# A change to a kernel

A Trainium2 kernel in raw Bass. Each change is traced through the code before it is run; then its result is given, and at the end why.

## The inputs

From the reference program:

~~~python
kernel_name = 'mk_adaln_d1_jaxref_r8_43ea11'
~~~

The reference program's inputs, by name, type and shape:

~~~text
L0_attn_x: float32 [4, 512, 256]
L0_attn_wq: float32 [256, 256]
L0_attn_wk: float32 [256, 64]
L0_attn_wv: float32 [256, 64]
L0_attn_wo: float32 [256, 256]
L0_ffn_gate_w: float32 [16, 256]
L0_ffn_expert_up_w: float32 [16, 352, 256]
L0_ffn_expert_down_w: float32 [16, 256, 176]
L0_ffn_shared_up_w: float32 [704, 256]
L0_ffn_shared_down_w: float32 [256, 352]
L0_c: float32 [4, 256]
L0_wmod: float32 [256, 1536]
~~~

## The kernel

This version passes the check below. Parts that the changes do not touch are left out, as marked.

~~~python
from contextlib import ExitStack
import numpy as np
import concourse.bass as bass
from concourse import mybir
P = 128
ALU = mybir.AluOpType
ACT = mybir.ActivationFunctionType
AX = mybir.AxisListType
F32 = mybir.dt.float32
I32 = mybir.dt.int32
U32 = mybir.dt.uint32
BF16 = mybir.dt.bfloat16
B, T, D = 4, 512, 256
NH, NKV, HD = 32, 8, 8
REP = NH // NKV
DC = D // P
QT = T // P
NT = B * QT
GH = NKV // 2
HH = NH // 2
E, I = 16, 176
G, TOPG, TOPK = 4, 2, 4
I1 = I - P
SCHUNKS = (P, P, 2 * I - 2 * P)
PARTS = 3
PR = PARTS * PARTS * HD
KR = 96
EPS = 1e-5
NEG = -1e30
REGION = B * T + P
TILES = B * T * TOPK // P + E - 1
ROW = D + 1 + E
DUMMY = E * REGION
ARENA = 40448
SCALE = float(HD) ** -0.5
S_UNITS = [2, 4, 8, 8]
E_UNITS = [GH * (q + 1) for q in range(QT)]
SA, CA, GA, SB, CB, GB = (DC * n for n in range(6))
def adaln_block(nc, x, wq, wk, wv, wo, gate_t, up_t, down_t, shared_up_t, shared_down_t, c_t, wmod, out):
    q_parts = nc.dram_tensor("q_parts", (B, 2, PARTS, PARTS, HD, HH, T), BF16, kind="Internal").ap()
    k_parts = nc.dram_tensor("k_parts", (B, 2, PARTS, PARTS, HD, GH, T), BF16, kind="Internal").ap()
    x_rows = nc.dram_tensor("x_rows", (DUMMY + P, ROW), F32, kind="Internal").ap()
    y_sum = [nc.dram_tensor(f"y_sum{i}", (B * T + P, D), F32, kind="Internal").ap() for i in range(2)]
    y_parts = nc.dram_tensor("y_parts", (2, 2, GH, REP, HD, T), F32, kind="Internal").ap()
    with ExitStack() as ctx:
        def sb(name, shape, dt=F32):
            return ctx.enter_context(nc.sbuf_tensor(name, shape, dt))
        def sem(name):
            return ctx.enter_context(nc.semaphore(name))
        bank = ctx.enter_context(nc.psum_tensor("bank", [P, 8, 512], F32))
# ... lines 51 to 53 left out
        earlier = sb("earlier", [P, E, E], BF16)
# ... lines 55 to 58 left out
        X = sb("X", [P, NT, D])
# ... lines 60 to 67 left out
        def region(start):
            place = [start]
            def take(*dims, dt=F32):
                n = int(np.prod(dims))
                words = n // 2 if dt == BF16 else n
                piece = arena[:, place[0]:place[0] + words]
                place[0] += words
                assert place[0] <= arena.shape[1]
                if dt != F32:
                    piece = piece.bitcast(dt)
                names = "abcd"[:len(dims)]
                return piece.rearrange(f"p ({' '.join(names)}) -> p {' '.join(names)}", **dict(zip(names, dims)))
# ... lines 80 to 82 left out
        Q = [take(QT, HH, P, dt=BF16) for s in range(2)]
        K = [take(GH, T, dt=BF16) for s in range(2)]
        K0 = [take(GH, T, dt=BF16) for s in range(2)]
        V = take(NT, NKV, 32)
        Vc = [take(QT, GH, 32) for s in range(2)]
        O = [take(REP, T) for s in range(2)]
        Yp = [take(T) for k in range(2)]
        Y = [take(T) for s in range(2)]
# ... lines 91 to 151 left out
        def at(t, i):
            if isinstance(i, int):
                return t[i]
            a, *rest = "abcdefgh"[:len(t.shape) - 1]
            rest = " ".join(rest)
            return t[bass.ds(i, 1)].rearrange(f"o {a} {rest} -> (o {a}) {rest}")
        names = """norm2 y_mm added ws_up_in norm_st norm_mv centred inverse_sd w_in wm_in wg_in cleared_q c_in wo_in const_done silu_c sc_bcast mod_done mod_used gate_mm gate_used v_ones
            ln_stats ln_sdev xn_ready tr_done h_ready qkv_done qkv_high v_done res1 mid_done res2 low_done
            q_out qkv_free
# ... lines 161 to 163 left out
            p_ready zero_done h2_ready numbered gate_in wu_in wd_in wd_zero ws_in filled sh_up sh_silu sh_a sh_down ys_ready
            ys_out0 ys_out1 y_zero subtracted sel_ready pos_done pos_used routed run_done table rows_out pad_out
            cleared tx_done xT_ready up_done silu_done a_ready ta_done aT_ready dn_done yo_ready extra scat0 scat1
            fin out_done""".split()
# ... lines 168 to 170 left out
        def credit():
            given[0] += 1
            return credits[:, given[0]:given[0] + 1]
        chained = [0]
        def link(eng, ins):
            chained[0] += 1
            ins.then_inc(s["chain"], 1)
            eng.wait_ge(s["chain"], chained[0])
# ... lines 179 to 201 left out
        STORES = 4 * PARTS
        def load_q(sp, b, h, q):
            sp.dma_start(Q[h][0:PR, q, :, :],
                         at(q_parts, b)[h].rearrange("j n d h t -> (j n d) h t")[:, :, q * P:q * P + P]
                         ).then_inc(q_in[h][q], 16)
        def load_k(sp, b, h, to, signal):
            sp.dma_start(to[h][0:PR, :, :], at(k_parts, b)[h].rearrange("n j d g t -> (n j d) g t")).then_inc(signal, 16)
# ... lines 209 to 211 left out
                def load_x(b):
                    sp.dma_start(X[:, b * QT:b * QT + QT, :], x[b].rearrange("(t p) d -> p t d", p=P)).then_inc(x_in[b], 16)
# ... lines 214 to 250 left out
                def step(ins):
                    n[0] += 1
                    ins.then_inc(s["pchain"], 1)
                    gp.wait_ge(s["pchain"], n[0])
                def low(b):
                    mid, low_ = parts[b % 2][:, :, 1, :], parts[b % 2][:, :, 2, :]
                    gp.wait_ge(s["mid_done"], 2 * b + 2)
                    nc.gpsimd.tensor_tensor(low_[:, 0:2], res[:, 0:2, :], mid[:, 0:2], ALU.subtract)
                    nc.gpsimd.tensor_tensor(low_[0:64, 2], res[0:64, 2, :], mid[0:64, 2],
                                            ALU.subtract).then_inc(s["low_done"], 1)
# ... lines 261 to 291 left out
                def deviation(b):
                    act.wait_ge(s["ln_stats"], b + 1)
                    nc.scalar.activation(ln_sd[:, :], ln_mv[:, :, 1], ACT.Sqrt,
                                         bias=eps[:, :]).then_inc(s["ln_sdev"], 1)
                def modulate(b):
                    act.wait_ge(s["tr_done"], b + 1)
                    for c in range(DC):
                        nc.scalar.activation(hT[:, c, :], bank[:, c, :], ACT.Identity, bias=mod[:, SA + c, b:b + 1],
                                             scale=mod[:, CA + c, b:b + 1]).then_inc(s["h_ready"], 1)
# ... lines 301 to 339 left out
                def norm(b):
                    dve.wait_ge(x_in[b], 16)
                    layer_norm(dve, b, lambda i: xn[:, i, :], turned=b)
# ... lines 343 to 364 left out
                def turn(b):
                    pe.wait_ge(s["xn_ready"], b + 1)
                    if b > 0:
                        pe.wait_ge(s["h_ready"], DC * b)
                    for c in range(DC):
                        for i in range(QT):
                            last = nc.tensor.transpose(bank[:, c, i * P:i * P + P], xn[:, i, c * P:c * P + P], ident[:, :])
                    last.then_inc(s["tr_done"], 1)
# ... lines 373 to 415 left out
        E_END = [sum(E_UNITS[:q + 1]) for q in range(QT)]
        E_TOT, S_TOT = sum(E_UNITS), sum(S_UNITS)
        S_AT = {(q, g): sum(S_UNITS[:q]) + (g // 2 if q == 0 else g * S_UNITS[q] // GH) for q in range(QT) for g in range(GH)}
        E_AT = {(q, g): sum(E_UNITS[:q]) + g * E_UNITS[q] // GH for q in range(QT) for g in range(GH)}
        MISC, OBANK = 7, 6
        TURNS, WO_USES = 4, 2
        def misc_base(b, h):
            return 3 if first(b, h) else 3 + (2 * TURNS + WO_USES) * b - (0 if h else WO_USES) + TURNS * h
        def first(b, h):
            return isinstance(b, int) and (b, h) == (0, 0)
        def turn_use(b, h, q):
            return misc_base(b, h) + (0 if q == QT - 1 else q + 1)
        def project_use(b, g):
            return misc_base(b, 0) + TURNS + g - 2
# ... lines 430 to 433 left out
        def s_units(q, g):
            return g % 2 if q == 0 else S_UNITS[q] // GH
        def s_heads(q, g, k):
            return (g - 1) * REP if q == 0 else g * REP + 2 * k * s_banks(q)[0]
        def s_banks(q):
            return {0: 4, 1: 2, 2: 1, 3: 1}[q], (q + 1) * P
        def prev(b, h):
            return (b, 0) if h else (b - 1, 1)
        def fetch_values(sp, b, h):
            sp.wait_ge(s["y_ready"], 2 * b + h + 1)
            sp.wait_ge(y_out[h], 16 + 128 * b + 128)
            sp.nop(nofuse=True)
            for k in range(2):
                sp.dma_start(Yp[k][:, :], y_parts[h, k].rearrange("g r d t -> (g r d) t")).then_inc(y_in[h], 16)
        def invert(dve, b, h, q):
            dve.wait_ge(y_in[h], 32 * b + 32)
            nc.vector.reciprocal(Yp[1][:, q * P:q * P + P], Yp[1][:, q * P:q * P + P]).then_inc(s["inverted"], 1)
        def normalise(dve, b, h):
            dve.wait_ge(s["inverted"], 4 * (2 * b + h) + 4)
            nc.vector.tensor_tensor(Y[h][:, :], Yp[0][:, :], Yp[1][:, :], ALU.mult).then_inc(s["y_ready"], 1)
        def turn_banks(b):
            return ((0, 1), 2) if b == 0 else ((3, 4), 5) if b == 1 else ((7, 6), 7)
        def turn(pe, b):
            (k0, k1), _ = turn_banks(b)
            pe.wait_ge(s["norm2"], b + 1)
            if b == B - 1:
                pe.wait_ge(s["ys_ready"], 2)
            for c, k in enumerate((k0, k1)):
                for i in range(QT):
                    last = nc.tensor.transpose(bank[:, k, i * P:i * P + P],
                                               rows[:, b * QT + i, c * P:c * P + P], ident[:, :])
            last.then_inc(s["tr_done"], 1)
        def out_of_psum_turned(act, b):
            act.wait_ge(s["tr_done"], B + b + 1)
            for c, k in enumerate(turn_banks(b)[0]):
                nc.scalar.activation(h2T[:, c, b * T:b * T + T], bank[:, k, :], ACT.Copy).then_inc(s["h_ready"], 1)
# ... lines 470 to 482 left out
        def deviation(act, b0, b1):
            act.wait_ge(s["norm_mv"], 1 + (b0 > 0))
            nc.scalar.activation(norm_sd[:, b0 * QT:b1 * QT], norm_mv[:, b0 * QT:b1 * QT, 1], ACT.Sqrt,
                                 bias=eps[:, :]).then_inc(s["ln_sdev"], 1)
        def norm_end(dve, b0, b1):
            dve.wait_ge(s["ln_sdev"], B + 1 + (b0 > 0))
            nc.vector.reciprocal(norm_rs[:, b0 * QT:b1 * QT], norm_sd[:, b0 * QT:b1 * QT]).then_inc(s["inverse_sd"], 1)
            dve.wait_ge(s["centred"], 1 + (b0 > 0))
            dve.wait_ge(s["inverse_sd"], 1 + (b0 > 0))
            for t in range(b0 * QT, b1 * QT):
                last = nc.vector.scalar_tensor_tensor(out=rows[:, t, 0:D], in0=rows[:, t, 0:D],
                                                      scalar=norm_rs[:, t:t + 1], in1=gate_bc[:, t // QT, 2, :],
                                                      op0=ALU.mult, op1=ALU.add)
                if t % QT == QT - 1:
                    last.then_inc(s["norm2"], 1)
        PLACE = {}
# ... lines 499 to 504 left out
        STEPS = 4
        TURNS_ = (TILES - 2) // STEPS
# ... lines 507 to 509 left out
        def over_tiles(eng, one):
            with eng.Fori(0, TURNS_) as trip:
                for i in range(STEPS):
                    one(STEPS * trip + i, i, True, True)
            for t in range(STEPS * TURNS_, TILES):
                one(t, t % STEPS, t + 1 < TILES, t + 2 < TILES)
        with nc.Block() as block:
            @block.sync
            def _(sp):
                def load_kv(b, h):
                    load_k(sp, b, h, K, k_in[h])
                    sp.dma_start(Vc[h][:, :, :, :],
                                 V[:, bass.ds(b * QT, QT), h * GH:h * GH + GH, :]).then_inc(k_in[h], 16)
                def put_negm(b, h, q):
                    sp.wait_ge(s["nm_split"], 8 + 16 * (2 * b + h) + 4 * q + 4)
                    sp.nop(nofuse=True)
                    for j in range(PARTS):
                        sp.dma_start(Q[h][PR + j:PR + j + 1, q, :, :],
                                     nm_parts[q % 2][:, j, :]).then_inc(nm_in[q % 2], 16)
                def send_values(b, h):
                    sp.wait_ge(s["o_free"], 1 + 4 * (2 * b + h) + 4)
                    sp.nop(nofuse=True)
                    for g in range(GH):
                        for k in range(2):
                            sp.dma_start(y_parts[h, k, g].rearrange("r d t -> d r t"),
                                         O[h][32 * g + HD * k:32 * g + HD * k + HD, :, :]).then_inc(y_out[h], 16)
                def half(b, h, loads=True, nxt=True, back=True):
# ... lines 537 to 549 left out
                    for q in range(QT):
                        if q == 1 and back:
                            fetch_values(sp, *prev(b, h))
                        if nxt and q > 0:
                            put_negm(b + h, 1 - h, q - 1)
                        if loads:
# ... lines 556 to 594 left out
                def load(t, i):
                    sp.nop(nofuse=True)
                    row = sp.value_load(tile_row[0:1, bass.ds(t, 1)], min_val=0, max_val=DUMMY)
                    sp.dma_start(xt[i], x_rows[bass.ds(row, P), :]).then_inc(xt_in[i], 16)
# ... lines 599 to 603 left out
                def one(t, i, more, far):
                    sp.wait_ge(s["tx_done"], 2 + t + 1)
                    sp.nop(nofuse=True)
                    sp.wait_ge(s["extra"], t + 1)
                    load(t + STEPS, i)
# ... lines 609 to 626 left out
            def _(pe):
                def q_first(q):
                    return 1 if q == 0 else 0
                def scores_for_max(b, h, q, g, k):
                    u = 2 * b + h
                    if g == q_first(q) and k == 0:
                        pe.wait_ge(q_in[h][q], 16 * b + 16)
                        if q == 0:
# ... lines 635 to 644 left out
                                             skip_group_check=True)
                        view = bank[:, buf + j, 0:heads * n].rearrange("p (i n) -> p i n", i=heads)
                        last = nc.tensor.matmul(view[:, :, n - P:n], ident_bf[:, :], mask_qk[:, 0:heads, :],
                                                start=False, stop=True, skip_group_check=True)
                    last.then_inc(s["s_ready"], 1)
                def scores(b, h, q, g, k):
                    u = 2 * b + h
                    if g == 0 and k == 0:
                        pe.wait_ge(nm_in[q % 2], 16 + 48 * (2 * u + q // 2) + 48)
                        if q == 0:
                            pe.wait_ge(k_in[h], 16 * 2 * b + 16 * 2)
                    unit = E_TOT * u + E_AT[q, g] + k
                    buf = 4 + (E_AT[q, g] + k) % 2
                    pe.wait_ge(s["st_free"], unit + 1)
                    nc.tensor.matmul(bank[:, buf, :], K[h][0:KR, g, k * P:(k + 1) * P],
                                     Q[h][0:KR, q, g * REP:g * REP + REP, :], start=True, stop=True,
                                     skip_group_check=True).then_inc(s["st_ready"], 1)
                def weigh_values(b, h, q):
                    u = 2 * b + h
                    pe.wait_ge(s["p_ready"], 16 * u + 4 * q + 4)
                    pe.wait_ge(s["o_free"], 4 * u + q + 1)
                    for kt in range(q + 1):
                        for g in range(GH):
                            last = nc.tensor.matmul(bank[32 * g:32 * g + 32, OBANK, :], Vc[h][:, kt, g, :],
                                                    pool[:, q % 2, g * QT + kt, :], start=(kt == 0), stop=(kt == q),
                                                    skip_group_check=True)
                    last.then_inc(s["av_done"], 1)
                def turn_max(b, h, q, use):
                    u = 2 * b + h
                    pe.wait_ge(s["s_free"], 2 + S_TOT * u + sum(S_UNITS[:q + 1]))
                    pe.wait_ge(s["misc_free"], use + 1)
                    nc.tensor.transpose(bank[0:HH, MISC, 0:P], negm[h][:, q, :], ident[:, :]).then_inc(s["misc_ready"], 1)
                def project(b, w, use):
                    pe.wait_ge(s["y_ready"], 1 + 2 * b + 2)
                    pe.wait_ge(s["misc_free"], use + 1)
                    for i in range(2):
                        t = (2 * w + i) * P
                        for h in range(2):
                            last = nc.tensor.matmul(bank[:, MISC, i * D:i * D + D], Y[h][:, t:t + P], wo_sb[:, h, :],
                                                    start=(h == 0 and i == 0), stop=(h == 1), skip_group_check=True)
                    last.then_inc(s["misc_ready"], 1)
                def half(b, h, nxt=True, back=True):
                    for q in range(QT):
                        for g in range(GH):
                            ne, ns = q + 1, (s_units(q, g) if nxt else 0)
                            for k in range(ne):
                                scores(b, h, q, g, k)
                                for j in range(k * ns // ne, (k + 1) * ns // ne):
                                    scores_for_max(b + h, 1 - h, q, g, j)
                            if g == 1 and q > 0:
                                weigh_values(b, h, q - 1)
                            elif g == 1 and back:
                                weigh_values(*prev(b, h), QT - 1)
                            if g == 2 and q == 0:
                                turn_max(b, h, QT - 1, turn_use(b, h, QT - 1))
                            elif g == 2 and nxt:
                                turn_max(b + h, 1 - h, q - 1, turn_use(b, h, q - 1))
                            if h == 0 and back and q == 3 and g >= 2:
                                project(b - 1, g - 2, project_use(b, g))
                pe.wait_ge(s["wo_in"], 16)
                for q in range(QT):
                    for g in range(GH):
                        for k in range(s_units(q, g)):
                            scores_for_max(0, 0, q, g, k)
                    if q > 0:
                        turn_max(0, 0, q - 1, q - 1)
                half(0, 0, back=False)
                with pe.Fori(0, B - 1) as b:
                    half(b, 1)
                    half(b + 1, 0)
                half(B - 1, 1, nxt=False)
                pe.wait_ge(s["s_free"], 2 + S_TOT * 2 * B)
                turn(pe, 0)
                weigh_values(B - 1, 1, QT - 1)
                pe.wait_ge(s["st_free"], 2 + E_TOT * 2 * B)
                pe.wait_ge(s["o_free"], 1 + 4 * 2 * B)
                pe.wait_ge(s["misc_free"], 1 + misc_base(B - 1, 1) + 1)
                def logits(b):
                    _, k2 = turn_banks(b)
                    pe.wait_ge(s["h_ready"], DC * (B + b) + DC)
                    for i in range(QT):
                        for c in range(DC):
                            t = b * T + i * P
                            last = nc.tensor.matmul(bank[:, k2, i * E:i * E + E], h2T[:, c, t:t + P], gate_sb[:, c, :],
                                                    start=(i == 0 and c == 0), stop=(c == DC - 1),
                                                    skip_group_check=True)
                    last.then_inc(s["lg_done"], 1)
                def shared_up(n, k):
                    v = 3 * n + k
                    if n > 0:
                        pe.wait_ge(s["sh_a"], v - 2)
                    w = SCHUNKS[k]
                    for i in range(2):
                        c0 = i * 2 * I + k * P
                        for c in range(DC):
                            last = nc.tensor.matmul(bank[0:w, 2 * k + i, :], ws_up[:, c, c0:c0 + w],
                                                    h2T[:, c, n * T:n * T + T], start=(c == 0), stop=(c == DC - 1))
                    last.then_inc(s["sh_up"], 1)
                def shared_down(n, h):
                    pe.wait_ge(s["sh_a"], 3 * n + 3)
                    if n > 0:
                        pe.wait_ge(s["ys_ready"], 2 * n - 1 + h)
                    if h == 0:
                        pe.wait_ge(s["lg_ready"], 3 if n == 0 else B)
                    elif n < B - 1:
                        pe.wait_ge(s["pos_used"], n + 2)
                    for i in range(2):
                        tok = (2 * h + i) * P
                        for k, w in enumerate(SCHUNKS):
                            last = nc.tensor.matmul(bank[:, 7 - h, i * D:i * D + D], aT[n % 2][0:w, k, tok:tok + P],
                                                    ws_down[0:w, k, :], start=(i == 0 and k == 0), stop=(k == 2),
                                                    skip_group_check=True)
                    last.then_inc(s["sh_down"], 1)
                def positions(m):
                    pe.wait_ge(s["sel_ready"], m + 1)
                    if m == 1:
                        pe.wait_ge(s["added"], 3)
                    if m > 1:
                        pe.wait_ge(s["ys_ready"], 2 * m - 2)
                    flat = sel_bf[:, :, :].rearrange("p t e -> p (t e)")
                    nc.tensor.matmul(bank[:, 6, 0:QT * E], before_bf[:, :], flat, start=True, stop=False,
                                     skip_group_check=True)
                    for i in range(1, QT):
                        nc.tensor.matmul(bank[:, 6, i * E:QT * E], ones_bf[:, :], flat[:, 0:(QT - i) * E],
                                         start=False, stop=(i == QT - 1), skip_group_check=True)
                    for i in range(QT):
                        last = nc.tensor.matmul(bank[:, 6, QT * E:QT * E + E], ones_bf[:, :],
                                                flat[:, i * E:i * E + E], start=False, stop=(i == QT - 1),
                                                skip_group_check=True)
                    last.then_inc(s["pos_done"], 1)
                def project_last(w):
                    if w == 0:
                        pe.wait_ge(s["y_ready"], 1 + 2 * B)
                    else:
                        pe.wait_ge(s["pos_used"], 1)
                    for i in range(2):
                        t = (2 * w + i) * P
                        for h in range(2):
                            last = nc.tensor.matmul(bank[:, 7 - w, i * D:i * D + D], Y[h][:, t:t + P], wo_sb[:, h, :],
                                                    start=(h == 0 and i == 0), stop=(h == 1), skip_group_check=True)
                    last.then_inc(s["y_mm"], 1)
                pe.wait_ge(s["gate_in"], 16)
                logits(0)
                turn(pe, 1)
                turn(pe, 2)
                logits(1)
                logits(2)
                pe.wait_ge(s["ws_up_in"], 16)
                positions(0)
                for m in range(B):
                    for k in range(3):
                        if m == 0:
                            pe.wait_ge(s["lg_ready"], min(k + 1, 2))
                        shared_up(m, k)
                        if k == 0 and m == B - 1:
                            positions(m)
                    if m == 1:
                        pe.wait_ge(s["lg_ready"], 3)
                        project_last(0)
                        project_last(1)
                    if m == 2:
                        turn(pe, B - 1)
                        logits(B - 1)
                    if m not in (0, B - 1):
                        positions(m)
                    if m > 0:
                        pe.wait_ge(s["ws_in"], 48)
                        shared_down(m - 1, 0)
                        shared_down(m - 1, 1)
                shared_down(B - 1, 0)
                shared_down(B - 1, 1)
                pe.wait_ge(s["sh_a"], 3 * B)
                pe.wait_ge(s["ys_ready"], 2 * B)
                def turn_rows(t, i):
                    pe.wait_ge(xt_in[i % STEPS], 16 * (t // STEPS) + 16)
                    for c in range(DC):
                        last = nc.tensor.transpose(bank[:, i % 2, c * P:c * P + P],
                                                   xt[i % STEPS][:, c * P:c * P + P], ident[:, :])
                    last.then_inc(s["tx_done"], 1)
                def expert_of(t):
                    return pe.value_load(tile_expert[0:1, bass.ds(t, 1)], min_val=0, max_val=E - 1)
                def up(t, i, e):
                    w = w_up.rearrange("p e c n -> p (e c n)")
                    pe.wait_ge(s["xT_ready"], 2 + t + 1)
                    pe.wait_ge(s["a_ready"], t + 1)
                    for c in range(DC):
                        last = nc.tensor.matmul(bank[:, 2 + i % 2, 0:2 * I], xT[i % 2][:, c, :],
                                                w[:, bass.ds(e * (DC * 2 * I) + c * 2 * I, 2 * I)],
                                                start=(c == 0), stop=(c == DC - 1))
                    last.then_inc(s["up_done"], 1)
                def turn_act(t, i):
                    pe.wait_ge(s["a_ready"], 2 + t + 1)
                    pe.wait_ge(s["aT_ready"], t + 1)
                    nc.tensor.transpose(bank[:, 4 + i % 2, 0:P], act_g[i % 2][:, 0:P], ident[:, :])
                    nc.tensor.transpose(bank[0:I1, 4 + i % 2, P:2 * P], act_g[i % 2][:, P:I],
                                        ident[:, :]).then_inc(s["ta_done"], 1)
                def down(t, i, e):
                    pe.wait_ge(s["aT_ready"], 2 + t + 1)
                    pe.wait_ge(s["yo_ready"], t + 1)
                    for c in range(2):
                        w = w_down[c].rearrange("p e n -> p (e n)")
                        last = nc.tensor.matmul(bank[:, 6 + i % 2, 0:D], actT[i % 2][:, c, :],
                                                w[:, bass.ds(e * D, D)], start=(c == 0), stop=(c == 1))
                    last.then_inc(s["dn_done"], 1)
                pe.wait_ge(s["table"], 1)
                pe.wait_ge(s["wu_in"], 32)
                pe.wait_ge(s["wd_in"], 32)
                pe.wait_ge(s["xT_ready"], 2)
                turn_rows(0, 0)
                turn_rows(1, 1)
                up(0, 0, expert_of(0))
                with pe.Fori(0, TURNS_) as trip:
                    e = None
                    for i in range(STEPS):
                        t = STEPS * trip + i
                        e_next = expert_of(t + 1)
                        turn_act(t, i)
                        up(t + 1, i + 1, e_next)
                        pe.wait_ge(s["xT_ready"], t + 3)
                        pe.wait_ge(xt_in[(i + 2) % STEPS], 16 * trip + 16 * ((i + 2) // STEPS) + 16)
                        j = (i + 2) % STEPS
                        for c in range(DC):
                            last = nc.tensor.transpose(bank[:, j % 2, c * P:c * P + P],
                                                       xt[j][:, c * P:c * P + P], ident[:, :])
                        last.then_inc(s["tx_done"], 1)
                        down(t, i, expert_of(t) if e is None else e)
                        e = e_next
                for t in range(STEPS * TURNS_, TILES):
                    turn_act(t, t % STEPS)
                    if t + 1 < TILES:
                        up(t + 1, (t + 1) % STEPS, expert_of(t + 1))
                    if t + 2 < TILES:
                        pe.wait_ge(s["xT_ready"], t + 3)
                        turn_rows(t + 2, (t + 2) % STEPS)
                    down(t, t % STEPS, expert_of(t))
            @block.scalar
            def _(act):
                def out_of_psum(b, h, q):
                    m = 4 * (2 * b + h) + q
                    act.wait_ge(s["av_done"], 2 + m + 1)
                    if q == 0:
                        act.wait_ge(y_out[h], 128 * b + 16)
                    nc.scalar.activation(O[h][:, :, q * P:q * P + P],
                                         bank[:, OBANK, :].rearrange("p (r t) -> p r t", r=REP),
                                         ACT.Copy).then_inc(s["o_free"], 1)
                def half(b, h, back=True, norm=False):
                    u = 2 * b + h
                    for q in range(QT):
                        act.wait_ge(s["av_done"], 4 * u + q + 1)
                        for g in range(GH):
                            for kt in range(q + 1):
                                unit = E_TOT * u + E_AT[q, g] + kt
                                buf = 4 + (E_AT[q, g] + kt) % 2
                                act.wait_ge(s["st_ready"], unit + 1)
                                nc.scalar.activation(pool[:, q % 2, g * QT + kt, :], bank[:, buf, :], ACT.Exp,
                                                     scale=SCALE).then_inc(s["st_free"], 1)
                            if norm and (q, g) == (QT - 1, 0):
                                deviation(act, 0, B - 1)
                            if g == 2 and q > 0:
                                out_of_psum(b, h, q - 1)
                            elif g == 2 and back:
                                out_of_psum(*prev(b, h), QT - 1)
                half(0, 0, back=False)
                with act.Fori(0, B - 1) as b:
                    half(b, 1)
                    half(b + 1, 0)
                half(B - 1, 1, norm=True)
                out_of_psum(B - 1, 1, QT - 1)
                out_of_psum_turned(act, 0)
                def logits_out(b):
                    act.wait_ge(s["lg_done"], b + 1)
                    nc.scalar.activation(logit[:, b * QT:b * QT + QT, :],
                                         bank[:, turn_banks(b)[1], 0:QT * E].rearrange("p (i e) -> p i e", i=QT),
                                         ACT.Copy).then_inc(s["lg_ready"], 1)
                def exponential(m):
                    act.wait_ge(s["subtracted"], m + 1)
                    nc.scalar.activation(rt[:, 0], rt[:, 0], ACT.Exp).then_inc(s["exp_l"], 1)
                def shared_silu(n, k):
                    v = 3 * n + k
                    act.wait_ge(s["sh_up"], v + 1)
                    if n > 0:
                        act.wait_ge(s["sh_a"], v - 2)
                    nc.scalar.activation(sg[k][0:SCHUNKS[k]], bank[0:SCHUNKS[k], 2 * k, :],
                                         ACT.Silu).then_inc(s["sh_silu"], 1)
# ... lines 929 to 959 left out
                def rows_out_of_psum(t, i):
                    act.wait_ge(s["tx_done"], 2 + t + 1)
                    act.wait_ge(s["up_done"], t + 1)
                    nc.scalar.activation(xT[i % 2].rearrange("p c n -> p (c n)"), bank[:, i % 2, 0:DC * P],
                                         ACT.Copy).then_inc(s["xT_ready"], 1)
                def silu(t, i):
                    act.wait_ge(s["up_done"], 2 + t + 1)
                    act.wait_ge(s["ta_done"], t + 1)
                    nc.scalar.activation(act_g[i % 2], bank[:, 2 + i % 2, 0:I], ACT.Silu).then_inc(s["silu_done"], 1)
                def act_out_of_psum(t, i):
                    act.wait_ge(s["ta_done"], 2 + t + 1)
                    act.wait_ge(s["dn_done"], t + 1)
                    nc.scalar.activation(actT[i % 2][:, 0, :], bank[:, 4 + i % 2, 0:P], ACT.Copy)
                    nc.scalar.activation(actT[i % 2][0:I1, 1, :], bank[0:I1, 4 + i % 2, P:2 * P],
                                         ACT.Copy).then_inc(s["aT_ready"], 1)
# ... lines 975 to 979 left out
                def one(t, i, more, far):
                    act_out_of_psum(t, i)
                    if more:
                        silu(t + 1, i + 1)
                    if far:
                        rows_out_of_psum(t + 2, i + 2)
                over_tiles(act, one)
            @block.gpsimd
            def _(gp):
                def mask(b, h, q, g):
                    unit = E_TOT * (2 * b + h) + E_AT[q, g] + E_UNITS[q] // GH
                    block_ = pool[:, q % 2, g * QT + q, :].rearrange("p (r t) -> p r t", r=REP)
                    gp.wait_ge(s["st_free"], 2 + unit)
                    gp.nop(nofuse=True)
                    nc.gpsimd.affine_select(out=block_, in_=block_, compare_op=ALU.is_ge, fill=0.0, base=0,
                                            pattern=[[0, REP], [1, P]], channel_multiplier=-1).then_inc(s["p_ready"], 1)
# ... lines 996 to 1011 left out
                def half(b, h, nxt=True):
                    for q in range(QT):
                        for g in range(GH):
                            mask(b, h, q, g)
                            if g == 2 and q == 0:
                                split(b, h, QT - 1, turn_use(b, h, QT - 1))
                            elif g == 2 and nxt:
                                split(b + h, 1 - h, q - 1, turn_use(b, h, q - 1))
                for q in range(QT - 1):
# ... lines 1021 to 1043 left out
                def add_rows(t, i, done):
                    gp.wait_ge(s["yo_ready"], 2 + t + 1)
                    if not isinstance(t, int) or t >= 2:
                        gp.wait_ge(scat[i % 2], done)
                    gp.nop(nofuse=True)
                    gp.indirect_dma_start(y_sum[i % 2], bass.IndirectOffsetOnAxis(ap=token_no[i % STEPS][:, :], axis=0),
                                          yo[i % STEPS], None, compute_op=ALU.add).then_inc(scat[i % 2], 16)
# ... lines 1051 to 1061 left out
            def _(dve):
# ... lines 1063 to 1078 left out
                def take_max(b, h, q, use):
                    u = 2 * b + h
                    dve.wait_ge(s["misc_ready"], use + 1)
                    dve.wait_ge(s["nm_split"], 16 * u + 4 * q + 4)
                    nc.vector.tensor_copy(nm_rows[q % 2][:, :], bank[0:HH, MISC, 0:P]).then_inc(s["misc_free"], 1)
                def residual(b, w, use):
                    dve.wait_ge(s["misc_ready"], use + 1)
                    dve.wait_ge(s["x2_ready"], 2 * b + w + 1)
                    g1 = gate_bc[:, bass.ds(b, 1), 0, :].to_broadcast([P, 2, D])
                    xt = X[:, bass.ds(b * QT + 2 * w, 2), :]
                    nc.vector.tensor_tensor(prod[:, :, :], bank[:, MISC, :].rearrange("p (i d) -> p i d", i=2), g1,
                                            ALU.mult).then_inc(s["misc_free"], 1)
                    dve.wait_ge(s["misc_free"], 1 + use + 1)
                    nc.vector.tensor_tensor(xt, xt, prod[:, :, :], ALU.add).then_inc(s["x2_ready"], 1)
                def half(b, h, nxt=True, back=True):
                    for q in range(QT):
                        for g in range(GH):
                            if nxt:
                                maxima(b + h, 1 - h, q, g)
                            if q == 3 and g < 2 and back:
                                invert(dve, *prev(b, h), 2 * g)
                                invert(dve, *prev(b, h), 2 * g + 1)
                            if q == 3 and g == 2 and back:
                                normalise(dve, *prev(b, h))
                            if g == 2 and q == 0:
                                take_max(b, h, QT - 1, turn_use(b, h, QT - 1))
                            elif g == 2 and nxt:
                                take_max(b + h, 1 - h, q - 1, turn_use(b, h, q - 1))
                            if h == 0 and back and q == 3 and g >= 2:
                                residual(b - 1, g - 2, project_use(b, g))
                for q in range(QT):
# ... lines 1110 to 1118 left out
                dve.wait_ge(k_in[1], 32 * B)
                norm_start(dve, 0, B - 1)
                norm_end(dve, 0, B - 1)
                count = [0]
                def step(ins):
                    count[0] += 1
                    ins.then_inc(s["route"], 1)
                    dve.wait_ge(s["route"], count[0])
                def over(a, k):
                    return a.unsqueeze(2).to_broadcast([P, QT, k])
                expd, score, msk, rank, sel, w, pos, tmp = (rt[:, i] for i in range(8))
                mx, total, inv, kept = (few[:, i, 0:QT] for i in range(4))
                def before(v, k, to):
                    mine = v[:, :, 0:k].unsqueeze(3).to_broadcast([P, QT, k, k])
                    other = v[:, :, 0:k].unsqueeze(2).to_broadcast([P, QT, k, k])
                    tri = earlier[:, 0:k, 0:k].unsqueeze(1).to_broadcast([P, QT, k, k])
                    greater, equal = (c.rearrange("p a b -> p (a b)")[:, 0:QT * k * k]
                                      .rearrange("p (t i j) -> p t i j", t=QT, i=k) for c in cmp)
                    step(nc.vector.tensor_tensor(greater, other, mine, ALU.is_gt))
                    step(nc.vector.tensor_tensor(equal, other, mine, ALU.is_equal))
                    step(nc.vector.tensor_tensor(equal, equal, tri, ALU.mult))
                    step(nc.vector.tensor_tensor(greater, greater, equal, ALU.add))
                    step(nc.vector.tensor_reduce(to[:, :, 0:k], greater, AX.X, ALU.add))
                def begin(m):
                    dve.wait_ge(s["lg_ready"], m + 1)
                    lg = logit[:, m * QT:m * QT + QT, :]
                    step(nc.vector.tensor_reduce(mx, lg, AX.X, ALU.max))
                    nc.vector.tensor_tensor(expd, lg, over(mx, E), ALU.subtract).then_inc(s["subtracted"], 1)
                def choose(m):
                    dve.wait_ge(s["exp_l"], m + 1)
                    step(nc.vector.tensor_reduce(total, expd, AX.X, ALU.add))
                    step(nc.vector.reciprocal(inv, total))
                    step(nc.vector.tensor_tensor(score, expd, over(inv, E), ALU.mult))
                    by_group = score.rearrange("p t (g e) -> p t g e", g=G)
                    step(nc.vector.tensor_reduce(tmp[:, :, 0:G], by_group, AX.X, ALU.max))
                    before(tmp, G, rank)
                    step(nc.vector.tensor_scalar(tmp[:, :, 0:G], rank[:, :, 0:G], float(TOPG), None, ALU.is_lt))
                    step(nc.vector.tensor_tensor(msk.rearrange("p t (g e) -> p t g e", g=G), by_group,
                                                 tmp[:, :, 0:G].unsqueeze(3).to_broadcast([P, QT, G, E // G]),
                                                 ALU.mult))
                    before(msk, E, rank)
                    if m > 0:
                        dve.wait_ge(s["pos_done"], m)
                    nc.vector.tensor_scalar(sel_bf[:, :, :], rank, float(TOPK), None,
                                            ALU.is_lt).then_inc(s["sel_ready"], 1)
                    step(nc.vector.tensor_scalar(sel, rank, float(TOPK), None, ALU.is_lt))
                    step(nc.vector.tensor_tensor(w, msk, sel, ALU.mult))
                    step(nc.vector.tensor_reduce(kept, w, AX.X, ALU.add))
                    step(nc.vector.tensor_scalar(mx, kept, 1e-20, None, ALU.add))
                    step(nc.vector.reciprocal(inv, mx))
                    step(nc.vector.tensor_tensor(rows[:, m * QT:m * QT + QT, D + 1:ROW], w, over(inv, E), ALU.mult))
                def place(m):
                    dve.wait_ge(s["pos_done"], m + 1)
                    ps = bank[:, 6, 0:QT * E].rearrange("p (t e) -> p t e", t=QT)
                    step(nc.vector.tensor_tensor(pos, ps, taken[:, :].unsqueeze(1).to_broadcast([P, QT, E]), ALU.add))
                    nc.vector.tensor_tensor(taken[:, :], taken[:, :], bank[:, 6, QT * E:QT * E + E],
                                            ALU.add).then_inc(s["pos_used"], 1)
                    dve.wait_ge(s["pos_used"], m + 1)
                    if m == B - 1:
                        nc.vector.tensor_copy(pad_row[:, :], taken[0:1, :]).then_inc(s["run_done"], 1)
                    wide = [P, QT, TOPK, E]
                    step(nc.vector.tensor_tensor(big[:, :, :, :], rank.unsqueeze(2).to_broadcast(wide),
                                                 PLACE["slot"].unsqueeze(1).unsqueeze(3).to_broadcast(wide),
                                                 ALU.is_equal))
                    step(nc.vector.tensor_tensor(big[:, :, :, :], big[:, :, :, :], pos.unsqueeze(2).to_broadcast(wide),
                                                 ALU.mult))
                    step(nc.vector.tensor_reduce(slot_f[:, :, :], big[:, :, :, :], AX.X, ALU.add))
                    nc.vector.tensor_copy(slots[:, m * QT:m * QT + QT, :], slot_f[:, :, :]).then_inc(s["routed"], 1)
                def last_residual(w):
                    dve.wait_ge(s["y_mm"], w + 1)
                    g1 = gate_bc[:, B - 1, 0, :].unsqueeze(1).to_broadcast([P, 2, D])
                    t = (B - 1) * QT + 2 * w
                    nc.vector.tensor_tensor(prod[:, :, :], bank[:, 7 - w, :].rearrange("p (i d) -> p i d", i=2), g1,
                                            ALU.mult).then_inc(s["added"], 1)
                    dve.wait_ge(s["added"], 2 * w + 1)
                    nc.vector.tensor_tensor(X[:, t:t + 2, :], X[:, t:t + 2, :], prod[:, :, :],
                                            ALU.add).then_inc(s["added"], 1)
                    dve.wait_ge(s["added"], 2 * w + 2)
                def shared_gated(n):
                    for k, w in enumerate(SCHUNKS):
                        dve.wait_ge(s["sh_silu"], 3 * n + k + 1)
                        if n >= 2:
                            dve.wait_ge(s["sh_down"], 2 * n - 2)
                        nc.vector.tensor_tensor(aT[n % 2][0:w, k, :], bank[0:w, 2 * k + 1, :], sg[k][0:w],
                                                ALU.mult).then_inc(s["sh_a"], 1)
                def tables():
                    n, tiles, start, end = (few[:, i, :] for i in range(4, 8))
                    step(nc.vector.tensor_tensor(n, taken[:, :], PLACE["first"], ALU.subtract))
                    square = [P, E, E]
                    ee = cmp[0][:, 0:E, :]
                    step(nc.vector.tensor_tensor(ee, n.unsqueeze(2).to_broadcast(square),
                                                 PLACE["k128"].unsqueeze(1).to_broadcast(square), ALU.is_gt))
                    step(nc.vector.tensor_reduce(tiles, ee, AX.X, ALU.add))
                    step(nc.vector.tensor_tensor(ee, earlier[:, :, :], tiles.unsqueeze(1).to_broadcast(square),
                                                 ALU.mult))
                    step(nc.vector.tensor_reduce(start, ee, AX.X, ALU.add))
                    step(nc.vector.tensor_tensor(end, start, tiles, ALU.add))
                    wide = [1, TILES, E]
                    past, weighed = (c[0:1, 0:TILES, :] for c in cmp)
                    step(nc.vector.tensor_tensor(past, PLACE["tile"][0:1].unsqueeze(2).to_broadcast(wide),
                                                 end[0:1].unsqueeze(1).to_broadcast(wide), ALU.is_ge))
                    step(nc.vector.tensor_tensor(weighed, past, tiles[0:1].unsqueeze(1).to_broadcast(wide), ALU.mult))
                    step(nc.vector.tensor_reduce(tab[:, 0, :], past, AX.X, ALU.add))
                    step(nc.vector.tensor_reduce(tab[:, 1, :], weighed, AX.X, ALU.add))
                    step(nc.vector.scalar_tensor_tensor(out=tab[:, 2, :], in0=tab[:, 1, :], scalar=-float(P),
                                                        in1=PLACE["tile128"][0:1], op0=ALU.mult, op1=ALU.add))
                    step(nc.vector.scalar_tensor_tensor(out=tab[:, 1, :], in0=tab[:, 0, :], scalar=float(REGION),
                                                        in1=tab[:, 2, :], op0=ALU.mult, op1=ALU.add))
                    step(nc.vector.tensor_scalar(tile_row[:, :], tab[:, 1, :], float(DUMMY), None, ALU.min))
                    nc.vector.tensor_scalar(tile_expert[:, :], tab[:, 0, :], float(E - 1), None,
                                            ALU.min).then_inc(s["table"], 1)
                dve.wait_ge(s["numbered"], 3)
                begin(0)
                for m in range(B):
                    choose(m)
                    if m == 1:
                        last_residual(0)
                        last_residual(1)
                    place(m)
                    if m + 1 < B:
                        begin(m + 1)
                    if m == 0:
                        dve.wait_ge(y_in[1], 32 * B)
                    if m == 0:
                        for q in range(QT):
                            invert(dve, B - 1, 1, q)
                        normalise(dve, B - 1, 1)
                    shared_gated(m)
                    if m == 1:
                        norm_start(dve, B - 1, B)
                        norm_end(dve, B - 1, B)
                tables()
                dve.wait_ge(s["sh_down"], 2 * B)
                for i in range(2):
                    last = nc.vector.memset(actT[i][:, 1, :], 0.0)
                last.then_inc(s["cleared"], 1)
                for name in "tx_done xT_ready up_done silu_done a_ready ta_done aT_ready dn_done yo_ready".split():
                    nc.vector.memset(credit(), 0.0).then_inc(s[name], 2)
                def extras(t, i, ins, done):
                    e = dve.value_load(tile_expert[0:1, bass.ds(t, 1)], min_val=0, max_val=E - 1)
                    dve.wait_ge(xt_in[i % STEPS], ins)
                    if not isinstance(t, int) or t >= STEPS:
                        dve.wait_ge(scat[i % 2], done)
                    nc.vector.tensor_copy(token_no[i % STEPS][:, :], xt[i % STEPS][:, D:D + 1])
                    nc.vector.tensor_copy(weight[i % STEPS][:, :],
                                          xt[i % STEPS][:, bass.ds(e + D + 1, 1)]).then_inc(s["extra"], 1)
                def gated(t, i):
                    dve.wait_ge(s["silu_done"], 2 + t + 1)
                    nc.vector.tensor_tensor(act_g[i % 2], bank[:, 2 + i % 2, I:2 * I], act_g[i % 2],
                                            ALU.mult).then_inc(s["a_ready"], 1)
                def weigh(t, i):
                    dve.wait_ge(s["dn_done"], 2 + t + 1)
                    nc.vector.tensor_scalar(yo[i % STEPS], bank[:, 6 + i % 2, 0:D], weight[i % STEPS][:, :], None,
                                            ALU.mult).then_inc(s["yo_ready"], 1)
                dve.wait_ge(s["table"], 1)
                extras(0, 0, 16, 0)
                extras(1, 1, 16, 0)
                gated(0, 0)
                def turn_of(trip):
                    for i in range(STEPS):
                        t = STEPS * trip + i
                        extras(t + 2, i + 2, 16 * trip + 16 * ((i + 2) // STEPS) + 16,
                               32 * trip + 16 * ((i + 2) // 2) - 16)
                        gated(t + 1, i + 1)
                        weigh(t, i)
                turn_of(0)
                with dve.Fori(1, TURNS_) as trip:
                    turn_of(trip)
                for t in range(STEPS * TURNS_, TILES):
                    if t + 2 < TILES:
                        extras(t + 2, t + 2, 16 * ((t + 2) // STEPS) + 16, 16 * ((t + 2) // 2) - 16)
                    if t + 1 < TILES:
                        gated(t + 1, t + 1)
                    weigh(t, t)
                for b in range(B):
                    x_b = X[:, b * QT:b * QT + QT, :]
                    g2 = gate_bc[:, b, 1, :].unsqueeze(1).to_broadcast([P, QT, D])
                    dve.wait_ge(back[b], 32)
                    nc.vector.tensor_tensor(y_back[:, b, 0], y_back[:, b, 0], y_back[:, b, 1],
                                            ALU.add).then_inc(s["fin"], 1)
                    dve.wait_ge(s["fin"], 3 * b + 1)
                    nc.vector.tensor_tensor(y_back[:, b, 0], y_back[:, b, 0], g2, ALU.mult).then_inc(s["fin"], 1)
                    dve.wait_ge(s["fin"], 3 * b + 2)
                    nc.vector.tensor_tensor(x_b, x_b, y_back[:, b, 0], ALU.add).then_inc(s["fin"], 1)
def kernel(L0_attn_x, L0_attn_wq, L0_attn_wk, L0_attn_wv, L0_attn_wo, L0_ffn_gate_w, L0_ffn_expert_up_w,
           L0_ffn_expert_down_w, L0_ffn_shared_up_w, L0_ffn_shared_down_w, L0_c, L0_wmod):
    import numpy as np
    import concourse.bacc as bacc
    from concourse.bass_utils import run_bass_kernel_spmd
    def cols(w, *dims, order):
        a = np.asarray(w)
        n = a.shape[0]
        return a.reshape(n, *dims).transpose(0, *(1 + i for i in order)).reshape(n, -1)
    a = np.asarray
    wq = cols(L0_attn_wq, 2, HH, HD, order=(0, 2, 1))
    wk = cols(L0_attn_wk, 2, GH, HD, order=(0, 2, 1))
    arrays = {
        "x": a(L0_attn_x), "wq": wq, "wk": wk, "wv": a(L0_attn_wv), "wo": a(L0_attn_wo),
        "gate_t": a(L0_ffn_gate_w).T, "up_t": a(L0_ffn_expert_up_w).transpose(0, 2, 1),
        "down_t": a(L0_ffn_expert_down_w).transpose(0, 2, 1), "shared_up_t": a(L0_ffn_shared_up_w).T,
        "shared_down_t": a(L0_ffn_shared_down_w).T, "c_t": a(L0_c).T, "wmod": a(L0_wmod),
    }
    arrays = {k: np.ascontiguousarray(v) for k, v in arrays.items()}
    nc = bacc.Bacc("TRN2", target_bir_lowering=False, num_devices=1)
    args = [nc.dram_tensor(k, v.shape, mybir.dt.from_np(v.dtype), kind="ExternalInput").ap() for k, v in arrays.items()]
    out = nc.dram_tensor("out", (B, T, D), F32, kind="ExternalOutput").ap()
    adaln_block(nc, *args, out)
    r = run_bass_kernel_spmd(nc, [arrays], core_ids=[0])
    return r.results[0]["out"]
~~~

## The check

Each version is built for the chip and then run in the instruction-level simulator with its race detector on. The run must end, and the outputs must be finite and agree with the reference within bounds. A version can fail by a data race, a semaphore race, a deadlock, NaN or inf, wrong values, a read of memory that it has not written, or a refusal by the build. The simulator fills memory that was never written with NaN and refuses most reads of bytes that still belong to an earlier tile. The race detector takes semaphore waits and drains, with what follows from them, as order. Queue order serves between TensorE's matmuls and transposes, except in the row-tile case below; on another engine it does not order a compute instruction's write after an earlier compute instruction's read, whatever the distance. It also counts as data races, when nothing orders them, two engines on one PSUM bank and 32-partition quadrant, reads included; two matmuls from different row tiles of one tiling mode into one bank and quadrant; and two Pool instructions in which different Q7 cores both read or both write the same 16 partitions, the cores being counted from each operand's start partition. A wait on an engine's compute instruction covers its earlier compute instructions. Most reads of SBUF or PSUM bytes last written under another tensor's name are refused, padding included.

## Change 1, to the kernel above

~~~diff
--- before.py
+++ after.py
@@ -757,8 +757,6 @@
                     last.then_inc(s["sh_down"], 1)
                 def positions(m):
                     pe.wait_ge(s["sel_ready"], m + 1)
-                    if m == 1:
-                        pe.wait_ge(s["added"], 3)
                     if m > 1:
                         pe.wait_ge(s["ys_ready"], 2 * m - 2)
                     flat = sel_bf[:, :, :].rearrange("p t e -> p (t e)")
@@ -776,7 +774,7 @@
                     if w == 0:
                         pe.wait_ge(s["y_ready"], 1 + 2 * B)
                     else:
-                        pe.wait_ge(s["pos_used"], 1)
+                        pe.wait_ge(s["pos_used"], 2)
                     for i in range(2):
                         t = (2 * w + i) * P
                         for h in range(2):
@@ -796,7 +794,7 @@
                         if m == 0:
                             pe.wait_ge(s["lg_ready"], min(k + 1, 2))
                         shared_up(m, k)
-                        if k == 0 and m == B - 1:
+                        if k == 0 and m in (1, B - 1):
                             positions(m)
                     if m == 1:
                         pe.wait_ge(s["lg_ready"], 3)
@@ -805,10 +803,12 @@
                     if m == 2:
                         turn(pe, B - 1)
                         logits(B - 1)
-                    if m not in (0, B - 1):
+                    if m not in (0, 1, B - 1):
                         positions(m)
                     if m > 0:
                         pe.wait_ge(s["ws_in"], 48)
+                        if m == 1:
+                            pe.wait_ge(s["added"], 3)
                         shared_down(m - 1, 0)
                         shared_down(m - 1, 1)
                 shared_down(B - 1, 0)
@@ -1231,12 +1231,12 @@
                 begin(0)
                 for m in range(B):
                     choose(m)
+                    place(m)
+                    if m + 1 < B:
+                        begin(m + 1)
                     if m == 1:
                         last_residual(0)
                         last_residual(1)
-                    place(m)
-                    if m + 1 < B:
-                        begin(m + 1)
                     if m == 0:
                         dve.wait_ge(y_in[1], 32 * B)
                     if m == 0:
~~~

### Trace

1. The diff, hunk by hunk.
 - `positions`: the `m == 1` wait on `added` >= 3 goes (bank 6, `sel_bf`).
 - `project_last(1)`: the `pos_used` threshold rises from 1 to 2 (bank 6).
 - PE loop: `positions(1)` moves up to between `shared_up(1, 0)` and `shared_up(1, 1)`.
 - PE loop: the late call now skips m = 1, and `added` >= 3 is awaited just before `shared_down(0, 0)` (banks 7, 6).
 - DVE loop: for m = 1, `place(1)` and `begin(2)` run ahead of both `last_residual` calls (`prod`, `X`, `taken`, `rt`, banks 6 and 7).

2. PE order with B = 4: `positions(0)`, `shared_up(0, 0..2)`, `shared_up(1, 0)`, `positions(1)`, `shared_up(1, 1)`, `shared_up(1, 2)`, `lg_ready` >= 3, `project_last(0)`, `project_last(1)`, `ws_in`, `added` >= 3, `shared_down(0, 0)`, `shared_down(0, 1)`. DVE order: all of m = 0 through `shared_gated(0)`, then `choose(1)`, `place(1)`, `begin(2)`, `last_residual(0)`, `last_residual(1)`, `shared_gated(1)`.

3. Without the `added` wait, can `positions(1)` overwrite bank 6 while `place(0)` reads it? It waits `sel_ready` >= 2. That second increment is in `choose(1)`, and DVE reaches it after `dve.wait_ge(s["pos_used"], m + 1)` in `place(0)`; both reads of bank 6 lie before that wait. The removed wait guarded the residual's reads of bank 6, which now come later. Closed.

4. Other earlier users of bank 6: `turn(pe, 2)` wrote banks 7 and 6, and ACT read them into `h2T`. `logits(2)` waits `h_ready` for that, on PE before `positions(0)`. `shared_up` uses `2 * k + i`, banks 0 to 5, so it never meets bank 6.

5. `project_last(1)` writes bank 6 after `positions(1)`. `place(1)` reads `ps`, steps, then reads the counts and raises `pos_used` to 2. The new threshold 2 covers both reads. Does the count start at 0? `place(m)` increments once and waits `m + 1`, which agrees. A threshold of 1 would have left the race open; 2 closes it.

6. `project_last(0)` writes bank 7, last used by `logits(2)` and read by ACT's `logits_out`. `pe.wait_ge(s["lg_ready"], 3)` still stands directly ahead, and `y_ready` 1 + 2B comes from `normalise(dve, B - 1, 1)` in DVE's m = 0.

7. `shared_down(0, 0)` writes bank 7 and `shared_down(0, 1)` bank 6. The residuals raise `added` to 1 (bank 7 read), 2, 3 (bank 6 read), 4. The wait at 3 precedes both matmul groups, so both reads are covered. The `pos_used` wait of 2 in `shared_down(0, 1)` is already met.

8. Deadlock? `positions(1)` needs `choose(1)`, which needs `exp_l` 2 and `pos_done` 1. `shared_up(1, 0)` ahead of it needs `sh_a` >= 1, from `shared_gated(0)`, which DVE runs before `choose(1)`. `place(1)` needs `pos_done` 2, now available before any projection. `begin(2)` needs `lg_ready` 3, from logits issued before `positions(0)`. `last_residual(0)` needs `y_mm` 1; PE reaches it through `shared_up(1, 1)` and `(1, 2)`, needing `sh_a` 2 and 3, both from `shared_gated(0)`. Then PE waits `added` 3, which DVE supplies without needing `shared_down`. No cycle among PE and DVE.

9. ACT is the remaining link: would `exponential(1)` stand behind `shared_silu(1, 1)`? That would close a cycle, as `shared_up(1, 1)` now follows `positions(1)`. The ACT loop is left out. The old code already puts `positions(3)` between `shared_up(3, 0)` and `shared_up(3, 1)`, so at m = 3 the exponential must precede the second SiLU; this shows nothing certain for m = 1, but no printed line makes a cycle.

10. DVE data: `place(1)` reads `rank` after `choose(1)`'s chained steps. `begin(2)` writes `mx` and `expd`, whose readers in `choose(1)` were each waited on by `step`. `last_residual` touches `prod`, `X`, `gate_bc`, with its own `added` waits; `norm_start(dve, B - 1, B)` still follows it. `sel_bf` is rewritten by `choose(2)` only after `pos_done` 2.

11. Later trips: `positions(2)` waits `ys_ready` 2, and `turn(pe, 3)` also waits it, after the shared-down results leave banks 7 and 6. `shared_down(1, 1)` waits `pos_used` 3. These are unchanged.

12. The riskiest new access is `project_last(1)` writing bank 6 after `positions(1)`; `pe.wait_ge(s["pos_used"], 2)` closes it, and the moved `added` wait guards the next writers. The unseen ACT order leaves some doubt about a hang. The forecast is a pass.

Verdict before the run: it passes the check (chance of passing: 87 in 100).

### Result

The version passed the check.

## Why change 1 passed

A near version failed with a data race:

~~~text
PsumBankConflict: PSUM bank conflict (core 0): DVE READ(bank) and the earlier PE WRITE(bank) both use PSUM bank 7, partitions 0-31, and nothing orders them: the earlier instruction is PE instruction #1790 and engine DVE is only synchronized with PE instructions through #1780.
Prior Instruction I-3004 :  PE Matmult out=[dt.float32@bank_set+3840:[[4096, 128], [1, 256]]] in=[dt.float32@arena_set+25472:[[40448, 96], [1, 256]], dt.float32@arena_set+35984:[[40448, 96], [1, 128]]] start_tensor_calc=False stop_tensor_calc=True tile_size=(128, 128) tile_position=(0, 0)  update:S[sh_down]++1
[cut]
~~~

From that version to this one:

~~~diff
--- before.py
+++ after.py
@@ -808,4 +808,6 @@
                     if m > 0:
                         pe.wait_ge(s["ws_in"], 48)
+                        if m == 1:
+                            pe.wait_ge(s["added"], 3)
                         shared_down(m - 1, 0)
                         shared_down(m - 1, 1)
~~~

The delicate place is bank 7, written twice by PE in trip m = 1. `project_last(0)` puts its product there, `last_residual(0)` reads it on DVE through `bank[:, 7 - w, :]`, and `shared_down(0, 0)` then writes `bank[:, 7 - h, ...]`, the same bank.

With `positions(1)` moved ahead, only `if m == 1: pe.wait_ge(s["added"], 3)` makes `shared_down(0, 0)` wait for that read. Its own waits, `sh_a` 3 and `lg_ready` 3, do not depend on the residual. `added` is 1 after the bank 7 read, 2 after the add and 3 after the bank 6 read, so 3 covers both banks.

The near version differs by that wait alone. The blamed PE write, at `bank_set+3840` (7 * 512 + 256) with 96 input rows and `sh_down`, is the last matmul of `shared_down(0, 0)`. The DVE read is likely `last_residual(0)`: counting the printed matmuls back from #1790, 6 for `shared_down(0, 0)` and 4 for `project_last(1)`, gives #1780, the end of `project_last(0)`, which `y_mm` 1 covers.

The rule is the check's, and the Trainium skill's PSUM page agrees: two engines on one bank and quadrant need order. Before the change, `positions(1)` carried the `added` wait ahead of `shared_down`.

On a chip. No chip run of this version is shown, and a pass in the simulator leaves that open.

The trace in hindsight. The forecast was right. Step 7 decided it: `added` reaches 3 only after both residual reads, and the wait stands before both `shared_down` groups. Step 5's threshold of 2 also recounts correctly, since `place(1)` raises `pos_used` to 2 after its bank 6 reads. Step 12 put that access first and the moved `added` wait second; the near run exercised the second.



Step 9 rested on the left-out ACT loop; the pass settles that its order makes no hang in the simulator. Step 11's reading that `ys_ready` marks the shared-down results leaving banks 7 and 6 also rested on unprinted lines.

To carry over. When a PE block that carries a cross-engine wait is moved earlier, list every later PE write to the PSUM banks which that wait also protected, and check that each still has a wait covering the other engine's read.
